# A change to a kernel

A Trainium2 kernel in Tile for eight cores. Each change is traced through the code before it is run; then its result is given, and at the end why.

## The reference

~~~python
import numpy as np
import jax
import jax.numpy as jnp
def _softmax(x, axis=-1):
    return jax.nn.softmax(x, axis=axis)
def _gelu(x):
    return jax.nn.gelu(x, approximate=True)
def _silu(x):
    return jax.nn.silu(x)
def _sigmoid(x):
    return jax.nn.sigmoid(x)
def _layernorm(x, axis=-1, eps=1e-05):
    m = jnp.mean(x, axis=axis, keepdims=True)
    v = jnp.var(x, axis=axis, keepdims=True)
    return (x - m) / jnp.sqrt(v + eps)
def _scatter_add(tgt, idx, src, axis=0):
    return tgt.at[idx].add(src)
def _segment_sum(src, seg, n):
    return jax.ops.segment_sum(src, seg, n)
kernel_name = 'mk_adj_ffn_d1_adj_r2_ceccd5'
def setup_float32(seed: int=0):
    np.random.seed(seed)
    _w = jnp.asarray
    def _rec_inputs():
        import jax
        import jax.numpy as jnp
        _gk = jax.random.key(0)
        x = -0.0002928 + 1 * jax.random.normal(jax.random.fold_in(_gk, 1), (16, 512, 128), jnp.float32)
        _a = jax.random.bernoulli(jax.random.fold_in(_gk, 2), 0.03125, (16, 512, 512))
        _a = jnp.logical_or(_a, jnp.swapaxes(_a, -1, -2))
        _a = jnp.logical_or(_a, jnp.eye(512, dtype=bool))
        _af = _a.astype(jnp.float32)
        _af = _af * jax.random.uniform(jax.random.fold_in(_gk, 3), (16, 512, 512), jnp.float32, 0.05, 1)
        adj = _af
        return (x, adj)
    x, adj = _rec_inputs()
    def _L0_gnn_setup():
        import jax, jax.numpy as jnp
        import numpy as np
        key = jax.random.key(0)
        k1, k2, k3, k4 = jax.random.split(key, 4)
        B, N, F_in, F_out = (8, 1024, 128, 128)
        x = jax.random.normal(k1, (B, N, F_in), dtype=jnp.float32)
        adj = jax.random.uniform(k2, (B, N, N), dtype=jnp.float32)
        stdv = 1.0 / np.sqrt(F_out)
        weight = jax.random.uniform(k3, (F_in, F_out), dtype=jnp.float32, minval=-stdv, maxval=stdv)
        bias = jax.random.uniform(k4, (F_out,), dtype=jnp.float32, minval=-stdv, maxval=stdv)
        return {'x': x, 'adj': adj, 'weight': weight, 'bias': bias}
    _L0_gnn_all = _L0_gnn_setup()
    _L0_gnn_in = {k: v for k, v in _L0_gnn_all.items() if k in ('weight', 'bias')}
    del _L0_gnn_all
    def _L0_ffn_setup():
        import jax, jax.numpy as jnp
        import numpy as np
        TOP_K = 2
        LN_EPS = 1e-05
        key = jax.random.key(0)
        ks = jax.random.split(key, 8)
        B, S, D, E, H = (16, 512, 128, 8, 512)
        x = jax.random.normal(ks[0], (B, S, D), dtype=jnp.float32)
        Wr = jax.random.normal(ks[1], (D, E), dtype=jnp.float32) * 0.1
        br = jnp.zeros((E,), dtype=jnp.float32)
        ln_g = jnp.ones((E, D), dtype=jnp.float32)
        ln_b = jnp.zeros((E, D), dtype=jnp.float32)
        W1 = jax.random.normal(ks[2], (E, D, H), dtype=jnp.float32) * (1.0 / np.sqrt(D))
        b1 = jnp.zeros((E, H), dtype=jnp.float32)
        W2 = jax.random.normal(ks[3], (E, H, D), dtype=jnp.float32) * (1.0 / np.sqrt(H))
        b2 = jnp.zeros((E, D), dtype=jnp.float32)
        return {'x': x, 'Wr': Wr, 'br': br, 'ln_g': ln_g, 'ln_b': ln_b, 'W1': W1, 'b1': b1, 'W2': W2, 'b2': b2}
    _L0_ffn_all = _L0_ffn_setup()
    _L0_ffn_in = {k: v for k, v in _L0_ffn_all.items() if k in ('Wr', 'br', 'ln_g', 'ln_b', 'W1', 'b1', 'W2', 'b2')}
    del _L0_ffn_all
    return {'x': x, 'adj': adj, 'L0_gnn_weight': _L0_gnn_in['weight'], 'L0_gnn_bias': _L0_gnn_in['bias'], 'L0_ffn_Wr': _L0_ffn_in['Wr'], 'L0_ffn_br': _L0_ffn_in['br'], 'L0_ffn_ln_g': _L0_ffn_in['ln_g'], 'L0_ffn_ln_b': _L0_ffn_in['ln_b'], 'L0_ffn_W1': _L0_ffn_in['W1'], 'L0_ffn_b1': _L0_ffn_in['b1'], 'L0_ffn_W2': _L0_ffn_in['W2'], 'L0_ffn_b2': _L0_ffn_in['b2']}
def reference_float32(x, adj, L0_gnn_weight, L0_gnn_bias, L0_ffn_Wr, L0_ffn_br, L0_ffn_ln_g, L0_ffn_ln_b, L0_ffn_W1, L0_ffn_b1, L0_ffn_W2, L0_ffn_b2):
    import jax
    import jax.numpy as jnp
    def _L0_gnn_ref(x, adj, weight, bias):
        import jax, jax.numpy as jnp
        import numpy as np
        support = jnp.einsum('bni,io->bno', x, weight)
        out = jnp.einsum('bnm,bmo->bno', adj, support)
        return out + bias
    def _L0_ffn_ref(x, Wr, br, ln_g, ln_b, W1, b1, W2, b2):
        import jax, jax.numpy as jnp
        import numpy as np
        TOP_K = 2
        LN_EPS = 1e-05
        B, S, D = x.shape
        N = B * S
        xt = x.reshape(N, D)
        logits = xt @ Wr + br
        probs = jax.nn.softmax(logits, axis=-1)
        top_p, top_idx = jax.lax.top_k(probs, TOP_K)
        weights = top_p / top_p.sum(axis=-1, keepdims=True)
        mu = xt.mean(axis=-1, keepdims=True)
        var = ((xt - mu) ** 2).mean(axis=-1, keepdims=True)
        xn = (xt - mu) * jax.lax.rsqrt(var + LN_EPS)
        xe = xn[None, :, :] * ln_g[:, None, :] + ln_b[:, None, :]
        h = jax.nn.gelu(jnp.einsum('end,edh->enh', xe, W1) + b1[:, None, :], approximate=False)
        y = jnp.einsum('enh,ehd->end', h, W2) + b2[:, None, :]
        y_tok = jnp.transpose(y, (1, 0, 2))
        sel = jnp.take_along_axis(y_tok, top_idx[:, :, None], axis=1)
        out = (weights[:, :, None] * sel).sum(axis=1)
        return out.reshape(B, S, D)
    x = x + _L0_gnn_ref(_layernorm(x, axis=-1), adj, L0_gnn_weight, L0_gnn_bias)
    x = x + _L0_ffn_ref(_layernorm(x, axis=-1), L0_ffn_Wr, L0_ffn_br, L0_ffn_ln_g, L0_ffn_ln_b, L0_ffn_W1, L0_ffn_b1, L0_ffn_W2, L0_ffn_b2)
    return x
_drawn_inputs = setup_float32
def setup_float32(seed=0):
    import zlib
    import numpy as np
    out = dict(_drawn_inputs(seed))
    spreads = {'L0_ffn_br': (0.0, 0.1),
     'L0_ffn_ln_g': (1.0, 0.2),
     'L0_ffn_ln_b': (0.0, 0.355),
     'L0_ffn_b1': (0.0, 0.357),
     'L0_ffn_b2': (0.0, 0.1)}
    factors = {}
    for name, (base, spread) in spreads.items():
        noise = np.random.default_rng([zlib.crc32(name.encode()), seed]).standard_normal(out[name].shape)
        drawn = base * np.exp(spread * noise) if base else spread * noise
        out[name] = jnp.asarray(drawn.astype(out[name].dtype))
    for name, factor in factors.items():
        out[name] = (out[name] * factor).astype(out[name].dtype)
    return out
def setup_inputs():
    return {k: jnp.asarray(v).astype(jnp.bfloat16) for k, v in setup_float32(0).items()}
def reference(**inputs):
    out = reference_float32(**{k: v.astype(jnp.float32) for k, v in inputs.items()})
    return jax.tree.map(lambda v: v.astype(jnp.bfloat16), out)
~~~

## The kernel

This version passes the check below.

~~~python
import numpy as np
import concourse.bass as bass
import concourse.tile as tile
from concourse import mybir
from concourse.replica_groups import get_cc_xor_peer_info
BF = mybir.dt.bfloat16
F32 = mybir.dt.float32
ALU = mybir.AluOpType
ACTF = mybir.ActivationFunctionType
AX = mybir.AxisListType
EPS = 1e-5
E, D, H, NT, NB = 8, 128, 512, 4, 2
def input_shard_spec():
    ax = ("core_a", "core_b", "hbm")
    return {"x": (ax, None, None), "adj": (ax, None, None)}
def bc(ap, dims):
    return bass.AP(tensor=ap.tensor, offset=ap.offset, ap=dims)
def kernel(tc, ins, outs):
    nc = tc.nc
    ins = {k: v[tuple(slice(None) for _ in v.shape)] for k, v in ins.items()}
    x, adj, out = ins["x"], ins["adj"], outs[0][:, :, :]
    ident_np = np.eye(128, dtype=np.float32)
    m_np = np.eye(128, dtype=np.float32)
    m_np[127, :] = -1.0
    m_np[:, 127] = 0.0
    ident_d = nc.inline_tensor(ident_np, name="ident_c")
    m_d = nc.inline_tensor(m_np, name="m_c")
    import contextlib
    with contextlib.ExitStack() as st:
        cp = st.enter_context(tc.sbuf_pool(name="cp", bufs=1))
        wk = st.enter_context(tc.sbuf_pool(name="wk", bufs=2))
        hp = st.enter_context(tc.sbuf_pool(name="hp", bufs=3))
        psA = st.enter_context(tc.psum_pool(name="psA", bufs=2))
        psH = st.enter_context(tc.psum_pool(name="psH", bufs=2))
        psY = st.enter_context(tc.psum_pool(name="psY", bufs=2))
        xA = cp.tile([128, NB, NT, D], BF, name="xA")
        adjT = [cp.tile([128, NT, 512], BF, name=f"adjT{b}") for b in range(NB)]
        xT = cp.tile([128, 1, NB * 512], BF, name="xT")
        WT = cp.tile([128, 1, D], BF, name="WT")
        xB = cp.tile([128, NB, NT, D], BF, name="xB")
        W = cp.tile([128, D], BF, name="W")
        Wr = cp.tile([128, E], BF, name="Wr")
        biasb = cp.tile([128, D], BF, name="biasb")
        biasc = cp.tile([128, 1], BF, name="biasc")
        brb = cp.tile([128, E], BF, name="brb")
        gT = cp.tile([128, E], BF, name="gT")
        bT = cp.tile([128, E], BF, name="bT")
        W1 = cp.tile([128, E, H], BF, name="W1")
        W2 = cp.tile([128, E, NT, D], BF, name="W2")
        b1p = cp.tile([128, E, H], BF, name="b1p")
        b2 = cp.tile([E, D], BF, name="b2")
        ident = cp.tile([128, 128], BF, name="ident")
        Mc = cp.tile([128, 128], BF, name="Mc")
        nc.sync.dma_start(out=xA[:, 0], in_=x[0].rearrange("(t p) d -> p t d", p=128))
        nc.scalar.dma_start(out=W[:], in_=ins["L0_gnn_weight"][:, :])
        nc.gpsimd.dma_start(out=ident[:], in_=ident_d[:])
        nc.gpsimd.dma_start(out=Mc[:], in_=m_d[:])
        nc.sync.dma_start_transpose(out=adjT[0][:], in_=adj[0])
        nc.sync.dma_start(out=xA[:, 1], in_=x[1].rearrange("(t p) d -> p t d", p=128))
        nc.sync.dma_start_transpose(out=WT[:], in_=ins["L0_gnn_weight"][:, :])
        nc.sync.dma_start_transpose(out=xT[:], in_=x.rearrange("b n d -> (b n) d"))
        nc.sync.dma_start_transpose(out=adjT[1][:], in_=adj[1])
        nc.scalar.dma_start(out=Wr[:], in_=ins["L0_ffn_Wr"][:, :])
        nc.scalar.dma_start(out=xB[:], in_=x.rearrange("b (p t) d -> p b t d", t=NT))
        bias = ins["L0_gnn_bias"]
        nc.gpsimd.dma_start(out=biasb[:], in_=bias[None, :].broadcast_to([128, D]))
        nc.gpsimd.dma_start(out=biasc[:], in_=bias[:, None])
        nc.gpsimd.dma_start(out=brb[:], in_=ins["L0_ffn_br"][None, :].broadcast_to([128, E]))
        with nc.allow_non_contiguous_dma("small transposed loads"):
            nc.gpsimd.dma_start(out=gT[:], in_=ins["L0_ffn_ln_g"].rearrange("e d -> d e"))
            nc.gpsimd.dma_start(out=bT[:], in_=ins["L0_ffn_ln_b"].rearrange("e d -> d e"))
        nc.gpsimd.dma_start(out=b2[:], in_=ins["L0_ffn_b2"][:, :])
        nc.scalar.dma_start(out=W1[:], in_=ins["L0_ffn_W1"].rearrange("e d h -> d e h"))
        nc.scalar.dma_start(out=W2[:], in_=ins["L0_ffn_W2"].rearrange("e (p c) d -> p e c d", c=NT))
        mhalf = cp.tile([128, NT], F32, name="mhalf")
        nc.gpsimd.memset(mhalf[:], -0.5)
        ones = cp.tile([128, 128], BF, name="ones")
        nc.gpsimd.memset(ones[:], 1.0)
        nc.gpsimd.memset(b1p[:], 0.0)
        nc.gpsimd.dma_start(out=b1p[127:128], in_=ins["L0_ffn_b1"][None, :, :])
        xn = [cp.tile([128, NT, D], BF, name=f"xn{b}") for b in range(NB)]
        for b in range(NB):
            nc.gpsimd.memset(xn[b][:, :, 127:128], 1.0)
        wwp = psA.tile([128, 32], F32, name="wwp", tag="pa")
        nc.tensor.matmul(wwp[:, 0:8], lhsT=WT[:, 0, :], rhs=Wr[:], start=True, stop=True)
        nc.tensor.matmul(wwp[:, 8:16], lhsT=ones[:], rhs=Wr[:], start=True, stop=True)
        nc.tensor.matmul(wwp[:, 16:24], lhsT=biasc[:, 0:1].broadcast_to([128, 128]), rhs=Wr[:], start=True, stop=True)
        wwh = cp.tile([128, E], BF, name="wwh")
        wwl = cp.tile([128, E], BF, name="wwl")
        cst = cp.tile([128, 16], F32, name="cst")
        nc.vector.tensor_copy(wwh[:], wwp[:, 0:8])
        nc.vector.tensor_tensor(wwl[:], wwp[:, 0:8], wwh[:], op=ALU.subtract)
        nc.vector.tensor_copy(cst[:], wwp[:, 8:24])
        W1f = cp.tile([128, E, NT, D], BF, name="W1f")
        L = cp.tile([128, E, 128], BF, name="L")
        def fold(e):
            nc.gpsimd.tensor_scalar(L[:, e, :], Mc[:], gT[:, e : e + 1], None, op0=ALU.mult)
            nc.gpsimd.tensor_copy(L[:, e, 127:128], bT[:, e : e + 1])
            ps = psY.tile([128, H], F32, name="fps", tag="py")
            nc.tensor.matmul(ps[:], lhsT=L[:, e, :], rhs=W1[:, e, :], start=True, stop=False)
            nc.tensor.matmul(ps[:], lhsT=ident[:], rhs=b1p[:, e, :], start=False, stop=True)
            nc.scalar.copy(W1f[:, e].rearrange("p c q -> p q c"), ps[:].rearrange("p (q c) -> p q c", c=NT))
        xb = cp.tile([128, NB, NT, D], F32, name="xb")
        nc.gpsimd.tensor_tensor(
            xb[:].rearrange("p b t d -> p (b t) d"), xB[:].rearrange("p b t d -> p (b t) d"),
            biasb[:].unsqueeze(1).broadcast_to([128, NB * NT, D]), op=ALU.add)
        def ln_stats(src_tiles):
            st_ = wk.tile([128, NT, 6], F32, name="bst")
            mv = wk.tile([128, NT, 2], F32, name="mv")
            for t in range(NT):
                nc.vector.bn_stats(st_[:, t], src_tiles(t))
            for t in range(NT):
                nc.vector.bn_aggr(mv[:, t], st_[:, t])
            r = wk.tile([128, NT], F32, name="r")
            ve = wk.tile([128, NT], F32, name="ve")
            nc.gpsimd.tensor_scalar(ve[:], mv[:, :, 1], EPS, None, op0=ALU.add)
            nc.gpsimd.tensor_tensor(r[:], ve[:], mhalf[:], op=ALU.pow)
            return mv, r
        x2 = [cp.tile([128, NT, D], F32, name=f"x2_{b}") for b in range(NB)]
        xnT = [cp.tile([128, 512], BF, name=f"xnT{b}") for b in range(NB)]
        G = [cp.tile([128, NT, E], F32, name=f"G{b}") for b in range(NB)]
        fin = [cp.tile([128, NT, D], BF, name=f"fin{b}") for b in range(NB)]
        acc = [cp.tile([128, NT, D], F32, name=f"acc{b}") for b in range(NB)]
        def phase_a(b):
            mv, r = ln_stats(lambda t: xA[:, b, t, :])
            xn0 = wk.tile([128, NT, D], BF, name="xn0")
            for t in range(NT):
                nc.vector.tensor_scalar(xn0[:, t], xA[:, b, t], mv[:, t, 0:1], r[:, t : t + 1],
                                        op0=ALU.subtract, op1=ALU.mult)
            zp = psA.tile([128, 512], F32, name="zp", tag="pa")
            for t in range(NT):
                nc.tensor.matmul(zp[:], lhsT=xn0[:, t], rhs=adjT[b][:, t, :], start=(t == 0), stop=(t == NT - 1))
            zT = wk.tile([128, 512], BF, name="zT")
            nc.vector.tensor_copy(zT[:], zp[:])
            zTv = zT[:].rearrange("p (q t) -> p t q", t=NT)
            xTv = xT[:, 0, b * 512 : (b + 1) * 512].rearrange("p (q t) -> p t q", t=NT)
            gp = psA.tile([128, NT, D], F32, name="gp", tag="pa")
            lg = psA.tile([128, NT, E], F32, name="lg", tag="pa")
            for t in range(NT):
                nc.tensor.matmul(gp[:, t], lhsT=zTv[:, t], rhs=W[:], start=True, stop=True)
            for t in range(NT):
                nc.tensor.matmul(lg[:, t], lhsT=zTv[:, t], rhs=wwh[:], start=True, stop=False)
                nc.tensor.matmul(lg[:, t], lhsT=zTv[:, t], rhs=wwl[:], start=False, stop=False)
                nc.tensor.matmul(lg[:, t], lhsT=xTv[:, t], rhs=Wr[:], start=False, stop=True)
            nc.vector.tensor_tensor(x2[b][:], gp[:], xb[:, b], op=ALU.add)
            mv2, r2 = ln_stats(lambda t: x2[b][:, t, :])
            u = wk.tile([128, NT], F32, name="u")
            nc.gpsimd.tensor_tensor(u[:], r2[:], r2[:], op=ALU.mult)
            nc.gpsimd.tensor_scalar(u[:], u[:], -EPS, 1.0 + EPS, op0=ALU.mult, op1=ALU.add)
            nc.gpsimd.tensor_tensor(u[:], u[:], mhalf[:], op=ALU.pow)
            nc.gpsimd.tensor_tensor(u[:], u[:], r2[:], op=ALU.mult)
            for t in range(NT):
                nc.vector.tensor_scalar(xn[b][:, t, 0:127], x2[b][:, t, 0:127], mv2[:, t, 0:1], u[:, t : t + 1],
                                        op0=ALU.subtract, op1=ALU.mult)
            rl = wk.tile([128, NT, E], F32, name="rl")
            t1 = wk.tile([128, NT, E], F32, name="t1")
            nc.vector.tensor_tensor(rl[:], lg[:], cst[:, 8:16].unsqueeze(1).broadcast_to([128, NT, E]), op=ALU.add)
            nc.vector.tensor_tensor(t1[:], cst[:, 0:8].unsqueeze(1).broadcast_to([128, NT, E]),
                                    mv2[:, :, 0:1].broadcast_to([128, NT, E]), op=ALU.mult)
            nc.vector.tensor_tensor(rl[:], rl[:], t1[:], op=ALU.subtract)
            nc.vector.tensor_tensor(rl[:], rl[:], r2[:].unsqueeze(2).broadcast_to([128, NT, E]), op=ALU.mult)
            nc.vector.tensor_tensor(rl[:], rl[:], brb[:].unsqueeze(1).broadcast_to([128, NT, E]), op=ALU.add)
            m8 = wk.tile([128, NT, 8], F32, name="m8")
            for t in range(NT):
                nc.vector.max(m8[:, t], rl[:, t])
            d12 = wk.tile([128, NT], F32, name="d12")
            nc.vector.tensor_tensor(d12[:], m8[:, :, 0], m8[:, :, 1], op=ALU.subtract)
            w12 = wk.tile([128, NT, 2], F32, name="w12")
            nc.scalar.activation(w12[:, :, 0], d12[:], ACTF.Tanh, scale=0.5)
            nc.scalar.activation(w12[:, :, 1], d12[:], ACTF.Tanh, scale=-0.5)
            nc.vector.tensor_scalar(w12[:], w12[:], 0.5, 0.5, op0=ALU.mult, op1=ALU.add)
            e1 = wk.tile([128, NT, E], F32, name="e1")
            e2 = wk.tile([128, NT, E], F32, name="e2")
            for k, ek in ((0, e1), (1, e2)):
                nc.vector.tensor_tensor(ek[:], rl[:], m8[:, :, k : k + 1].broadcast_to([128, NT, E]), op=ALU.is_equal)
                nc.vector.tensor_tensor(ek[:], ek[:], w12[:, :, k : k + 1].broadcast_to([128, NT, E]), op=ALU.mult)
            nc.vector.tensor_tensor(G[b][:], e1[:], e2[:], op=ALU.add)
            tp = psA.tile([128, 512], BF, name="tp", tag="pa")
            for t in range(NT):
                nc.tensor.transpose(tp[:, t * 128 : (t + 1) * 128], xn[b][:, t, :], ident[:])
            nc.vector.tensor_copy(xnT[b][:], tp[:])
            Gb = wk.tile([128, NT, E], BF, name="Gb")
            nc.gpsimd.tensor_copy(Gb[:], G[b][:])
            gtp = psA.tile([E, 512], BF, name="gtp", tag="pa")
            for t in range(NT):
                nc.tensor.transpose(gtp[:, t * 128 : (t + 1) * 128], Gb[:, t, :], ident[:])
            GT = wk.tile([E, 512], BF, name="GT")
            nc.vector.tensor_copy(GT[:], gtp[:])
            b2p = psA.tile([128, NT, D], F32, name="b2p", tag="pa")
            for t in range(NT):
                nc.tensor.matmul(b2p[:, t], lhsT=GT[:, t * 128 : (t + 1) * 128], rhs=b2[:], start=True, stop=True)
            nc.vector.tensor_tensor(acc[b][:], b2p[:], x2[b][:], op=ALU.add)
        def ffn(b, e):
            hs = []
            for hh in range(2):
                hps = psH.tile([128, 2, 512], F32, name="hps")
                for c in range(2):
                    nc.tensor.matmul(hps[:, c], lhsT=W1f[:, e, hh * 2 + c], rhs=xnT[b][:], start=True, stop=True)
                h = hp.tile([128, 2, 512], BF, name="h")
                nc.scalar.activation(h[:], hps[:], ACTF.Gelu)
                hs.append(h)
            yp = psY.tile([128, NT, D], F32, name="yp", tag="py")
            for t in range(NT):
                for c in range(NT):
                    nc.tensor.matmul(yp[:, t], lhsT=hs[c // 2][:, c % 2, t * 128 : (t + 1) * 128], rhs=W2[:, e, c],
                                     start=(c == 0), stop=(c == NT - 1))
            for t in range(NT):
                dst = fin[b] if e == E - 1 else acc[b]
                nc.vector.scalar_tensor_tensor(dst[:, t], yp[:, t], G[b][:, t, e : e + 1], acc[b][:, t],
                                               op0=ALU.mult, op1=ALU.add)
        recv = [cp.tile([128, 7, NT, D], BF, name=f"recv{b}") for b in range(NB)]
        for e in range(E):
            fold(e)
        phase_a(0)
        phase_a(1)
        for b in range(NB):
            for e in range(E):
                ffn(b, e)
        for b in range(NB):
            nc.gpsimd.memset(recv[b][:], 0.0)
        ov = out.rearrange("(r b) (p t) d -> b p r (t d)", b=NB, t=NT)
        with tc.collective(replica_groups=[list(range(8))], shared_outs=[r[:] for r in recv], sems=NB) as cc:
            for b in range(NB):
                for arm in tc.SwitchCoreId([mybir.EngineType.Pool], n=512):
                    rank = arm.logical % 8
                    if rank != 0:
                        peer = get_cc_xor_peer_info(arm.logical, rank, node_id_4=arm.node_id_4)
                        cc.remote_dma(recv[b][:, rank - 1], fin[b][:], remote_sem=cc.sems[b], pid=peer.peer_pid,
                                      routing_id=peer.peer_routing_id, dma_engine_mask=peer.peer_dma_mask)
                    else:
                        tot = 0
                        cc.wait_entry_barrier(synchronizes=[recv[b][:]])
                        for r in range(1, 8):
                            pr = get_cc_xor_peer_info(arm.logical, r, node_id_4=arm.node_id_4)
                            tot += bin(pr.peer_dma_mask).count("1")
                        cc.wait_inc(cc.sems[b], tot, acquire=[recv[b][:]])
                nc.sync.dma_start(out=ov[b][:, 0, :], in_=fin[b][:].rearrange("p t d -> p (t d)"))
                nc.sync.dma_start(out=ov[b][:, 1:8, :], in_=recv[b][:].rearrange("p r t d -> p r (t d)"))
~~~

## The check

Each version is built for the chip and then run in the instruction-level simulator with its race detector on. The run must end, and the outputs must be finite and agree with the reference within bounds. A version can fail by a data race, a semaphore race, a deadlock, NaN or inf, wrong values, a read of memory that it has not written, or a refusal by the build. The simulator fills memory that was never written with NaN and refuses most reads of bytes that still belong to an earlier tile. Tile gives a tile its slot at its first write; tiles of one tag take their slots in the order in which the code first writes them, while other ready work may be reordered; a deadlock over slots is found when the kernel is built. The race detector takes semaphore waits and drains, with what follows from them, as order. Queue order serves between TensorE's matmuls and transposes, except in the row-tile case below; on another engine it does not order a compute instruction's write after an earlier compute instruction's read, whatever the distance. It also counts as data races, when nothing orders them, two engines on one PSUM bank and 32-partition quadrant, reads included; two matmuls from different row tiles of one tiling mode into one bank and quadrant; and two Pool instructions in which different Q7 cores both read or both write the same 16 partitions, the cores being counted from each operand's start partition. A wait on an engine's compute instruction covers its earlier compute instructions. Most reads of SBUF or PSUM bytes last written under another tensor's name are refused, padding included.

## Change 1, to the kernel above

~~~diff
--- before.py
+++ after.py
@@ -1,3 +1,5 @@
+import contextlib
+import ml_dtypes
 import numpy as np
 import concourse.bass as bass
 import concourse.tile as tile
@@ -5,234 +7,327 @@
 from concourse.replica_groups import get_cc_xor_peer_info
 BF = mybir.dt.bfloat16
 F32 = mybir.dt.float32
+I32 = mybir.dt.int32
 ALU = mybir.AluOpType
 ACTF = mybir.ActivationFunctionType
-AX = mybir.AxisListType
+ENG = mybir.EngineType
 EPS = 1e-5
 E, D, H, NT, NB = 8, 128, 512, 4, 2
+MAGIC = 0x5F3759DF
 def input_shard_spec():
     ax = ("core_a", "core_b", "hbm")
     return {"x": (ax, None, None), "adj": (ax, None, None)}
-def bc(ap, dims):
-    return bass.AP(tensor=ap.tensor, offset=ap.offset, ap=dims)
 def kernel(tc, ins, outs):
     nc = tc.nc
     ins = {k: v[tuple(slice(None) for _ in v.shape)] for k, v in ins.items()}
     x, adj, out = ins["x"], ins["adj"], outs[0][:, :, :]
-    ident_np = np.eye(128, dtype=np.float32)
-    m_np = np.eye(128, dtype=np.float32)
-    m_np[127, :] = -1.0
-    m_np[:, 127] = 0.0
-    ident_d = nc.inline_tensor(ident_np, name="ident_c")
-    m_d = nc.inline_tensor(m_np, name="m_c")
-    import contextlib
+    c_np = np.zeros((128, 256), dtype=np.float32)
+    c_np[:, :128] = np.eye(128)
+    c_np[:, 128:] = np.eye(128)
+    c_np[127, 128:] = -1.0
+    c_np[:, 255] = 0.0
+    c_d = nc.inline_tensor(c_np.astype(ml_dtypes.bfloat16), name="const_c")
     with contextlib.ExitStack() as st:
         cp = st.enter_context(tc.sbuf_pool(name="cp", bufs=1))
         wk = st.enter_context(tc.sbuf_pool(name="wk", bufs=2))
         hp = st.enter_context(tc.sbuf_pool(name="hp", bufs=3))
-        psA = st.enter_context(tc.psum_pool(name="psA", bufs=2))
+        psX = st.enter_context(tc.psum_pool(name="psX", bufs=1))
+        psZ = st.enter_context(tc.psum_pool(name="psZ", bufs=1))
         psH = st.enter_context(tc.psum_pool(name="psH", bufs=2))
         psY = st.enter_context(tc.psum_pool(name="psY", bufs=2))
-        xA = cp.tile([128, NB, NT, D], BF, name="xA")
-        adjT = [cp.tile([128, NT, 512], BF, name=f"adjT{b}") for b in range(NB)]
-        xT = cp.tile([128, 1, NB * 512], BF, name="xT")
-        WT = cp.tile([128, 1, D], BF, name="WT")
-        xB = cp.tile([128, NB, NT, D], BF, name="xB")
-        W = cp.tile([128, D], BF, name="W")
-        Wr = cp.tile([128, E], BF, name="Wr")
-        biasb = cp.tile([128, D], BF, name="biasb")
-        biasc = cp.tile([128, 1], BF, name="biasc")
-        brb = cp.tile([128, E], BF, name="brb")
-        gT = cp.tile([128, E], BF, name="gT")
-        bT = cp.tile([128, E], BF, name="bT")
-        W1 = cp.tile([128, E, H], BF, name="W1")
-        W2 = cp.tile([128, E, NT, D], BF, name="W2")
-        b1p = cp.tile([128, E, H], BF, name="b1p")
-        b2 = cp.tile([E, D], BF, name="b2")
-        ident = cp.tile([128, 128], BF, name="ident")
-        Mc = cp.tile([128, 128], BF, name="Mc")
-        nc.sync.dma_start(out=xA[:, 0], in_=x[0].rearrange("(t p) d -> p t d", p=128))
+        def T(name, shape, dt=BF):
+            return cp.tile(shape, dt, name=name)
+        xA = [T(f"xA{b}", [128, NT, D]) for b in range(NB)]
+        adjT = [T(f"adjT{b}", [128, NT, 512]) for b in range(NB)]
+        xT = T("xT", [128, 1, NB * 512])
+        W, Wr, WT = T("W", [128, D]), T("Wr", [128, E]), T("WT", [128, D])
+        cst_c = T("cst_c", [128, 256])
+        ident, Mc = cst_c[:, 0:128], cst_c[:, 128:256]
+        pack, packT = T("pack", [128, 128]), T("packT", [128, 33])
+        selr = T("selr", [128, 128])
+        brb = T("brb", [128, E])
+        W1, W2 = T("W1", [128, E, H]), T("W2", [128, E, NT, D])
+        b1, b2 = T("b1", [E, H]), T("b2", [E, D])
+        sel = T("sel", [E, E, 128])
+        L, W1f = T("L", [128, E, 128]), T("W1f", [128, E, NT, D])
+        wwh, wwl, cst = T("wwh", [128, E]), T("wwl", [128, E]), T("cst", [128, 16], F32)
+        ones = T("ones", [128, 128])
+        xn0 = [T(f"xn0_{b}", [128, NT, D]) for b in range(NB)]
+        xn = [T(f"xn{b}", [128, NT, D]) for b in range(NB)]
+        zT = [T(f"zT{b}", [128, 512]) for b in range(NB)]
+        xnT = [T(f"xnT{b}", [128, 512]) for b in range(NB)]
+        G = [T(f"G{b}", [128, NT, E], F32) for b in range(NB)]
+        Gb = [T(f"Gb{b}", [128, NT, E]) for b in range(NB)]
+        GT = [T(f"GT{b}", [E, 512]) for b in range(NB)]
+        acc = [T(f"acc{b}", [128, NT, D], F32) for b in range(NB)]
+        pieces = [(0, 0, 4), (1, 0, 2), (1, 2, 2)]
+        fin = [T(f"fin{i}", [128, n, D]) for i, (b, t0, n) in enumerate(pieces)]
+        recv = [T(f"recv{i}", [128, 7, n, D]) for i, (b, t0, n) in enumerate(pieces)]
+        warm = T("warm", [128, 8], F32)
+        V, P, A, PE = nc.vector, nc.gpsimd, nc.scalar, nc.tensor
+        man = tc.manual_schedule(engines={ENG.PE, ENG.Activation, ENG.DVE, ENG.Pool, ENG.SP})
+        man.__enter__()
+        w1v = ins["L0_ffn_W1"].rearrange("e d h -> d e h")
+        w2v = ins["L0_ffn_W2"].rearrange("e (p c) d -> p e c d", c=NT)
+        nc.sync.dma_start(out=xA[0][:], in_=x[0].rearrange("(t p) d -> p t d", p=128))
+        nc.sync.dma_start_transpose(out=adjT[0][:], in_=adj[0])
+        nc.sync.dma_start_transpose(out=xT[:], in_=x.rearrange("b n d -> (b n) d"))
+        nc.sync.dma_start(out=W1[:, 0:2], in_=w1v[:, 0:2])
+        nc.sync.dma_start(out=xA[1][:], in_=x[1].rearrange("(t p) d -> p t d", p=128))
+        nc.sync.dma_start(out=W1[:, 2:4], in_=w1v[:, 2:4])
+        nc.sync.dma_start(out=W2[:, 0:2], in_=w2v[:, 0:2])
+        nc.sync.dma_start_transpose(out=adjT[1][:], in_=adj[1])
+        nc.sync.dma_start(out=W1[:, 4:6], in_=w1v[:, 4:6])
+        nc.sync.dma_start(out=W2[:, 2:4], in_=w2v[:, 2:4])
+        nc.sync.dma_start(out=W1[:, 6:8], in_=w1v[:, 6:8])
+        nc.sync.dma_start(out=W2[:, 4:8], in_=w2v[:, 4:8])
+        P.memset(pack[:], 0.0)
+        nc.scalar.dma_start(out=cst_c[:], in_=c_d[:])
         nc.scalar.dma_start(out=W[:], in_=ins["L0_gnn_weight"][:, :])
-        nc.gpsimd.dma_start(out=ident[:], in_=ident_d[:])
-        nc.gpsimd.dma_start(out=Mc[:], in_=m_d[:])
-        nc.sync.dma_start_transpose(out=adjT[0][:], in_=adj[0])
-        nc.sync.dma_start(out=xA[:, 1], in_=x[1].rearrange("(t p) d -> p t d", p=128))
-        nc.sync.dma_start_transpose(out=WT[:], in_=ins["L0_gnn_weight"][:, :])
-        nc.sync.dma_start_transpose(out=xT[:], in_=x.rearrange("b n d -> (b n) d"))
-        nc.sync.dma_start_transpose(out=adjT[1][:], in_=adj[1])
         nc.scalar.dma_start(out=Wr[:], in_=ins["L0_ffn_Wr"][:, :])
-        nc.scalar.dma_start(out=xB[:], in_=x.rearrange("b (p t) d -> p b t d", t=NT))
-        bias = ins["L0_gnn_bias"]
-        nc.gpsimd.dma_start(out=biasb[:], in_=bias[None, :].broadcast_to([128, D]))
-        nc.gpsimd.dma_start(out=biasc[:], in_=bias[:, None])
-        nc.gpsimd.dma_start(out=brb[:], in_=ins["L0_ffn_br"][None, :].broadcast_to([128, E]))
-        with nc.allow_non_contiguous_dma("small transposed loads"):
-            nc.gpsimd.dma_start(out=gT[:], in_=ins["L0_ffn_ln_g"].rearrange("e d -> d e"))
-            nc.gpsimd.dma_start(out=bT[:], in_=ins["L0_ffn_ln_b"].rearrange("e d -> d e"))
-        nc.gpsimd.dma_start(out=b2[:], in_=ins["L0_ffn_b2"][:, :])
-        nc.scalar.dma_start(out=W1[:], in_=ins["L0_ffn_W1"].rearrange("e d h -> d e h"))
-        nc.scalar.dma_start(out=W2[:], in_=ins["L0_ffn_W2"].rearrange("e (p c) d -> p e c d", c=NT))
-        mhalf = cp.tile([128, NT], F32, name="mhalf")
-        nc.gpsimd.memset(mhalf[:], -0.5)
-        ones = cp.tile([128, 128], BF, name="ones")
-        nc.gpsimd.memset(ones[:], 1.0)
-        nc.gpsimd.memset(b1p[:], 0.0)
-        nc.gpsimd.dma_start(out=b1p[127:128], in_=ins["L0_ffn_b1"][None, :, :])
-        xn = [cp.tile([128, NT, D], BF, name=f"xn{b}") for b in range(NB)]
+        P.dma_start(out=pack[0:8], in_=ins["L0_ffn_ln_g"][:, :])
+        P.dma_start(out=pack[8:16], in_=ins["L0_ffn_ln_b"][:, :])
+        P.dma_start(out=pack[32:33], in_=ins["L0_gnn_bias"][None, :])
+        P.dma_start(out=b1[:], in_=ins["L0_ffn_b1"][:, :])
+        P.dma_start(out=brb[:], in_=ins["L0_ffn_br"][None, :].broadcast_to([128, E]))
+        P.dma_start(out=b2[:], in_=ins["L0_ffn_b2"][:, :])
+        V.memset(warm[:], 0.0)
+        V.memset(selr[:], 0.0)
+        V.memset(selr[32:33], 1.0)
+        V.memset(ones[:], 1.0)
+        V.memset(sel[:], 0.0)
         for b in range(NB):
-            nc.gpsimd.memset(xn[b][:, :, 127:128], 1.0)
-        wwp = psA.tile([128, 32], F32, name="wwp", tag="pa")
-        nc.tensor.matmul(wwp[:, 0:8], lhsT=WT[:, 0, :], rhs=Wr[:], start=True, stop=True)
-        nc.tensor.matmul(wwp[:, 8:16], lhsT=ones[:], rhs=Wr[:], start=True, stop=True)
-        nc.tensor.matmul(wwp[:, 16:24], lhsT=biasc[:, 0:1].broadcast_to([128, 128]), rhs=Wr[:], start=True, stop=True)
-        wwh = cp.tile([128, E], BF, name="wwh")
-        wwl = cp.tile([128, E], BF, name="wwl")
-        cst = cp.tile([128, 16], F32, name="cst")
-        nc.vector.tensor_copy(wwh[:], wwp[:, 0:8])
-        nc.vector.tensor_tensor(wwl[:], wwp[:, 0:8], wwh[:], op=ALU.subtract)
-        nc.vector.tensor_copy(cst[:], wwp[:, 8:24])
-        W1f = cp.tile([128, E, NT, D], BF, name="W1f")
-        L = cp.tile([128, E, 128], BF, name="L")
-        def fold(e):
-            nc.gpsimd.tensor_scalar(L[:, e, :], Mc[:], gT[:, e : e + 1], None, op0=ALU.mult)
-            nc.gpsimd.tensor_copy(L[:, e, 127:128], bT[:, e : e + 1])
-            ps = psY.tile([128, H], F32, name="fps", tag="py")
-            nc.tensor.matmul(ps[:], lhsT=L[:, e, :], rhs=W1[:, e, :], start=True, stop=False)
-            nc.tensor.matmul(ps[:], lhsT=ident[:], rhs=b1p[:, e, :], start=False, stop=True)
-            nc.scalar.copy(W1f[:, e].rearrange("p c q -> p q c"), ps[:].rearrange("p (q c) -> p q c", c=NT))
-        xb = cp.tile([128, NB, NT, D], F32, name="xb")
-        nc.gpsimd.tensor_tensor(
-            xb[:].rearrange("p b t d -> p (b t) d"), xB[:].rearrange("p b t d -> p (b t) d"),
-            biasb[:].unsqueeze(1).broadcast_to([128, NB * NT, D]), op=ALU.add)
-        def ln_stats(src_tiles):
-            st_ = wk.tile([128, NT, 6], F32, name="bst")
-            mv = wk.tile([128, NT, 2], F32, name="mv")
-            for t in range(NT):
-                nc.vector.bn_stats(st_[:, t], src_tiles(t))
-            for t in range(NT):
-                nc.vector.bn_aggr(mv[:, t], st_[:, t])
-            r = wk.tile([128, NT], F32, name="r")
-            ve = wk.tile([128, NT], F32, name="ve")
-            nc.gpsimd.tensor_scalar(ve[:], mv[:, :, 1], EPS, None, op0=ALU.add)
-            nc.gpsimd.tensor_tensor(r[:], ve[:], mhalf[:], op=ALU.pow)
-            return mv, r
-        x2 = [cp.tile([128, NT, D], F32, name=f"x2_{b}") for b in range(NB)]
-        xnT = [cp.tile([128, 512], BF, name=f"xnT{b}") for b in range(NB)]
-        G = [cp.tile([128, NT, E], F32, name=f"G{b}") for b in range(NB)]
-        fin = [cp.tile([128, NT, D], BF, name=f"fin{b}") for b in range(NB)]
-        acc = [cp.tile([128, NT, D], F32, name=f"acc{b}") for b in range(NB)]
-        def phase_a(b):
-            mv, r = ln_stats(lambda t: xA[:, b, t, :])
-            xn0 = wk.tile([128, NT, D], BF, name="xn0")
-            for t in range(NT):
-                nc.vector.tensor_scalar(xn0[:, t], xA[:, b, t], mv[:, t, 0:1], r[:, t : t + 1],
-                                        op0=ALU.subtract, op1=ALU.mult)
-            zp = psA.tile([128, 512], F32, name="zp", tag="pa")
-            for t in range(NT):
-                nc.tensor.matmul(zp[:], lhsT=xn0[:, t], rhs=adjT[b][:, t, :], start=(t == 0), stop=(t == NT - 1))
-            zT = wk.tile([128, 512], BF, name="zT")
-            nc.vector.tensor_copy(zT[:], zp[:])
-            zTv = zT[:].rearrange("p (q t) -> p t q", t=NT)
+            V.memset(xn[b][:, :, 127:128], 1.0)
+        A.activation(warm[:], warm[:], ACTF.Gelu)
+        def bn(mv, src):
+            s6 = wk.tile([128, NT, 6], F32, name="s6")
+            for t in range(NT):
+                V.bn_stats(s6[:, t], src(t))
+                V.bn_aggr(mv[:, t], s6[:, t])
+        def newton(y, vv, n):
+            nh = wk.tile([128, 8], F32, name="nh")
+            ib = wk.tile([128, 8], I32, name="ib")
+            s = wk.tile([128, 8], F32, name="ns")
+            V.tensor_scalar(ib[:, :n], vv[:, :n].bitcast(I32), 1, None, op0=ALU.logical_shift_right)
+            V.tensor_scalar(y[:, :n].bitcast(I32), ib[:, :n], -1, MAGIC, op0=ALU.mult, op1=ALU.add)
+            V.tensor_scalar(nh[:, :n], vv[:, :n], -0.5, None, op0=ALU.mult)
+            for _ in range(2):
+                V.tensor_tensor(s[:, :n], y[:, :n], nh[:, :n], op=ALU.mult)
+                V.tensor_tensor(s[:, :n], s[:, :n], y[:, :n], op=ALU.mult)
+                V.scalar_tensor_tensor(y[:, :n], s[:, :n], 1.5, y[:, :n], op0=ALU.add, op1=ALU.mult)
+        mv1 = [T(f"mv1_{b}", [128, NT, 2], F32) for b in range(NB)]
+        mv2 = [T(f"mv2_{b}", [128, NT, 2], F32) for b in range(NB)]
+        y1 = [T(f"y1_{b}", [128, 8], F32) for b in range(NB)]
+        y2 = [T(f"y2_{b}", [128, 8], F32) for b in range(NB)]
+        def ln1_newton(b):
+            vv = wk.tile([128, 8], F32, name="vv")
+            V.tensor_scalar(vv[:, 0:4], mv1[b][:, :, 1], EPS, None, op0=ALU.add)
+            newton(y1[b], vv, 4)
+        def ln1_apply(b, eng, ts=range(NT)):
+            for t in ts:
+                eng.tensor_scalar(xn0[b][:, t], xA[b][:, t], mv1[b][:, t, 0:1], y1[b][:, t : t + 1],
+                                  op0=ALU.subtract, op1=ALU.mult)
+        def zmm(b):
+            zp = psZ.tile([128, 512], F32, name="zp", tag="pz")
+            for t in range(NT):
+                PE.matmul(zp[:], lhsT=xn0[b][:, t], rhs=adjT[b][:, t, :], start=(t == 0), stop=(t == NT - 1))
+            return zp
+        def gnn(b):
+            zTv = zT[b][:].rearrange("p (q t) -> p t q", t=NT)
             xTv = xT[:, 0, b * 512 : (b + 1) * 512].rearrange("p (q t) -> p t q", t=NT)
-            gp = psA.tile([128, NT, D], F32, name="gp", tag="pa")
-            lg = psA.tile([128, NT, E], F32, name="lg", tag="pa")
-            for t in range(NT):
-                nc.tensor.matmul(gp[:, t], lhsT=zTv[:, t], rhs=W[:], start=True, stop=True)
-            for t in range(NT):
-                nc.tensor.matmul(lg[:, t], lhsT=zTv[:, t], rhs=wwh[:], start=True, stop=False)
-                nc.tensor.matmul(lg[:, t], lhsT=zTv[:, t], rhs=wwl[:], start=False, stop=False)
-                nc.tensor.matmul(lg[:, t], lhsT=xTv[:, t], rhs=Wr[:], start=False, stop=True)
-            nc.vector.tensor_tensor(x2[b][:], gp[:], xb[:, b], op=ALU.add)
-            mv2, r2 = ln_stats(lambda t: x2[b][:, t, :])
-            u = wk.tile([128, NT], F32, name="u")
-            nc.gpsimd.tensor_tensor(u[:], r2[:], r2[:], op=ALU.mult)
-            nc.gpsimd.tensor_scalar(u[:], u[:], -EPS, 1.0 + EPS, op0=ALU.mult, op1=ALU.add)
-            nc.gpsimd.tensor_tensor(u[:], u[:], mhalf[:], op=ALU.pow)
-            nc.gpsimd.tensor_tensor(u[:], u[:], r2[:], op=ALU.mult)
-            for t in range(NT):
-                nc.vector.tensor_scalar(xn[b][:, t, 0:127], x2[b][:, t, 0:127], mv2[:, t, 0:1], u[:, t : t + 1],
-                                        op0=ALU.subtract, op1=ALU.mult)
+            gp = psX.tile([128, NT, D], F32, name="gp")
+            lg = psZ.tile([128, NT, E], F32, name="lg", tag="pz")
+            PE.matmul(gp[:], lhsT=selr[:], rhs=pack[:].unsqueeze(1).broadcast_to([128, NT, D]), start=True, stop=False, skip_group_check=True)
+            for t in range(NT):
+                PE.matmul(gp[:, t], lhsT=xTv[:, t], rhs=ident, start=False, stop=False, skip_group_check=True)
+                PE.matmul(gp[:, t], lhsT=zTv[:, t], rhs=W[:], start=False, stop=True, skip_group_check=True)
+            for t in range(NT):
+                PE.matmul(lg[:, t], lhsT=zTv[:, t], rhs=wwh[:], start=True, stop=False)
+                PE.matmul(lg[:, t], lhsT=zTv[:, t], rhs=wwl[:], start=False, stop=False)
+                PE.matmul(lg[:, t], lhsT=xTv[:, t], rhs=Wr[:], start=False, stop=True)
+            return gp, lg
+        def ln2_newton(b):
+            vv = wk.tile([128, 8], F32, name="vv")
+            V.tensor_scalar(vv[:, 0:4], mv2[b][:, :, 1], EPS, None, op0=ALU.add)
+            V.tensor_scalar(vv[:, 4:8], mv2[b][:, :, 1], 1.0 + EPS, EPS * EPS, op0=ALU.mult, op1=ALU.add)
+            newton(y2[b], vv, 8)
+        def ln2_apply(b, gp):
+            for t in range(NT):
+                V.tensor_scalar(xn[b][:, t, 0:127], gp[:, t, 0:127], mv2[b][:, t, 0:1], y2[b][:, 4 + t : 5 + t],
+                                op0=ALU.subtract, op1=ALU.mult)
+        def xn_transpose(b):
+            tp = psZ.tile([128, 512], BF, name="tp", tag="pz")
+            for t in range(NT):
+                PE.transpose(tp[:, t * 128 : (t + 1) * 128], xn[b][:, t, :], ident)
+            V.tensor_copy(xnT[b][:], tp[:])
+        def logits(b, lg):
             rl = wk.tile([128, NT, E], F32, name="rl")
+            V.tensor_tensor(rl[:], lg[:], cst[:, 8:16].unsqueeze(1).broadcast_to([128, NT, E]), op=ALU.add)
+            return rl
+        def routing(b, rl, eng):
             t1 = wk.tile([128, NT, E], F32, name="t1")
-            nc.vector.tensor_tensor(rl[:], lg[:], cst[:, 8:16].unsqueeze(1).broadcast_to([128, NT, E]), op=ALU.add)
-            nc.vector.tensor_tensor(t1[:], cst[:, 0:8].unsqueeze(1).broadcast_to([128, NT, E]),
-                                    mv2[:, :, 0:1].broadcast_to([128, NT, E]), op=ALU.mult)
-            nc.vector.tensor_tensor(rl[:], rl[:], t1[:], op=ALU.subtract)
-            nc.vector.tensor_tensor(rl[:], rl[:], r2[:].unsqueeze(2).broadcast_to([128, NT, E]), op=ALU.mult)
-            nc.vector.tensor_tensor(rl[:], rl[:], brb[:].unsqueeze(1).broadcast_to([128, NT, E]), op=ALU.add)
+            eng.tensor_tensor(t1[:], cst[:, 0:8].unsqueeze(1).broadcast_to([128, NT, E]),
+                              mv2[b][:, :, 0:1].broadcast_to([128, NT, E]), op=ALU.mult)
+            eng.tensor_tensor(rl[:], rl[:], t1[:], op=ALU.subtract)
+            eng.tensor_tensor(rl[:], rl[:], y2[b][:, 0:4].unsqueeze(2).broadcast_to([128, NT, E]), op=ALU.mult)
+            eng.tensor_tensor(rl[:], rl[:], brb[:].unsqueeze(1).broadcast_to([128, NT, E]), op=ALU.add)
             m8 = wk.tile([128, NT, 8], F32, name="m8")
             for t in range(NT):
-                nc.vector.max(m8[:, t], rl[:, t])
+                V.max(m8[:, t], rl[:, t])
             d12 = wk.tile([128, NT], F32, name="d12")
-            nc.vector.tensor_tensor(d12[:], m8[:, :, 0], m8[:, :, 1], op=ALU.subtract)
+            eng.tensor_tensor(d12[:], m8[:, :, 0], m8[:, :, 1], op=ALU.subtract)
             w12 = wk.tile([128, NT, 2], F32, name="w12")
-            nc.scalar.activation(w12[:, :, 0], d12[:], ACTF.Tanh, scale=0.5)
-            nc.scalar.activation(w12[:, :, 1], d12[:], ACTF.Tanh, scale=-0.5)
-            nc.vector.tensor_scalar(w12[:], w12[:], 0.5, 0.5, op0=ALU.mult, op1=ALU.add)
+            A.activation(w12[:, :, 0], d12[:], ACTF.Tanh, scale=0.5)
+            A.activation(w12[:, :, 1], d12[:], ACTF.Tanh, scale=-0.5)
             e1 = wk.tile([128, NT, E], F32, name="e1")
             e2 = wk.tile([128, NT, E], F32, name="e2")
             for k, ek in ((0, e1), (1, e2)):
-                nc.vector.tensor_tensor(ek[:], rl[:], m8[:, :, k : k + 1].broadcast_to([128, NT, E]), op=ALU.is_equal)
-                nc.vector.tensor_tensor(ek[:], ek[:], w12[:, :, k : k + 1].broadcast_to([128, NT, E]), op=ALU.mult)
-            nc.vector.tensor_tensor(G[b][:], e1[:], e2[:], op=ALU.add)
-            tp = psA.tile([128, 512], BF, name="tp", tag="pa")
-            for t in range(NT):
-                nc.tensor.transpose(tp[:, t * 128 : (t + 1) * 128], xn[b][:, t, :], ident[:])
-            nc.vector.tensor_copy(xnT[b][:], tp[:])
-            Gb = wk.tile([128, NT, E], BF, name="Gb")
-            nc.gpsimd.tensor_copy(Gb[:], G[b][:])
-            gtp = psA.tile([E, 512], BF, name="gtp", tag="pa")
-            for t in range(NT):
-                nc.tensor.transpose(gtp[:, t * 128 : (t + 1) * 128], Gb[:, t, :], ident[:])
-            GT = wk.tile([E, 512], BF, name="GT")
-            nc.vector.tensor_copy(GT[:], gtp[:])
-            b2p = psA.tile([128, NT, D], F32, name="b2p", tag="pa")
-            for t in range(NT):
-                nc.tensor.matmul(b2p[:, t], lhsT=GT[:, t * 128 : (t + 1) * 128], rhs=b2[:], start=True, stop=True)
-            nc.vector.tensor_tensor(acc[b][:], b2p[:], x2[b][:], op=ALU.add)
-        def ffn(b, e):
-            hs = []
-            for hh in range(2):
-                hps = psH.tile([128, 2, 512], F32, name="hps")
-                for c in range(2):
-                    nc.tensor.matmul(hps[:, c], lhsT=W1f[:, e, hh * 2 + c], rhs=xnT[b][:], start=True, stop=True)
-                h = hp.tile([128, 2, 512], BF, name="h")
-                nc.scalar.activation(h[:], hps[:], ACTF.Gelu)
-                hs.append(h)
-            yp = psY.tile([128, NT, D], F32, name="yp", tag="py")
-            for t in range(NT):
+                V.tensor_tensor(ek[:], rl[:], m8[:, :, k : k + 1].broadcast_to([128, NT, E]), op=ALU.is_equal)
+            eng.tensor_scalar(w12[:], w12[:], 0.5, 0.5, op0=ALU.mult, op1=ALU.add)
+            for k, ek in ((0, e1), (1, e2)):
+                eng.tensor_tensor(ek[:], ek[:], w12[:, :, k : k + 1].broadcast_to([128, NT, E]), op=ALU.mult)
+            eng.tensor_tensor(G[b][:], e1[:], e2[:], op=ALU.add)
+            eng.tensor_copy(Gb[b][:], G[b][:])
+        def gate_T(b):
+            gtp = psZ.tile([E, 512], BF, name="gtp", tag="pz")
+            for t in range(NT):
+                PE.transpose(gtp[:, t * 128 : (t + 1) * 128], Gb[b][:, t, :], ident)
+            V.tensor_copy(GT[b][:], gtp[:])
+        def b2_acc(b, gp):
+            for t in range(NT):
+                PE.matmul(gp[:, t], lhsT=GT[b][:, t * 128 : (t + 1) * 128], rhs=b2[:], start=False, stop=True,
+                          skip_group_check=True)
+            A.copy(acc[b][:], gp[:])
+        def fold(e):
+            ps = psY.tile([128, H], F32, name="fps", tag="py")
+            PE.matmul(ps[:], lhsT=L[:, e, :], rhs=W1[:, e, :], start=True, stop=False)
+            PE.matmul(ps[:], lhsT=sel[:, e, :], rhs=b1[:], start=False, stop=True)
+            A.copy(W1f[:, e].rearrange("p c q -> p q c"), ps[:].rearrange("p (q c) -> p q c", c=NT))
+        hs = {}
+        def Hs(b, e, g):
+            hps = psH.tile([128, NT, 256], F32, name="hps")
+            for c in range(NT):
+                PE.matmul(hps[:, c], lhsT=W1f[:, e, c], rhs=xnT[b][:, g * 256 : (g + 1) * 256], start=True, stop=True)
+            h = hp.tile([128, NT, 256], BF, name="h")
+            A.activation(h[:], hps[:], ACTF.Gelu)
+            hs[b, e, g] = h
+        def Ys(b, e, g):
+            h = hs.pop((b, e, g))
+            yp = psY.tile([128, 2, D], F32, name="yp", tag="py")
+            for t in range(2):
                 for c in range(NT):
-                    nc.tensor.matmul(yp[:, t], lhsT=hs[c // 2][:, c % 2, t * 128 : (t + 1) * 128], rhs=W2[:, e, c],
-                                     start=(c == 0), stop=(c == NT - 1))
-            for t in range(NT):
-                dst = fin[b] if e == E - 1 else acc[b]
-                nc.vector.scalar_tensor_tensor(dst[:, t], yp[:, t], G[b][:, t, e : e + 1], acc[b][:, t],
-                                               op0=ALU.mult, op1=ALU.add)
-        recv = [cp.tile([128, 7, NT, D], BF, name=f"recv{b}") for b in range(NB)]
-        for e in range(E):
+                    PE.matmul(yp[:, t], lhsT=h[:, c, t * 128 : (t + 1) * 128], rhs=W2[:, e, c],
+                              start=(c == 0), stop=(c == NT - 1))
+            return yp
+        def comb(b, e, g, yp):
+            for t in range(2):
+                tt = 2 * g + t
+                if e == E - 1:
+                    dst = fin[0][:, tt] if b == 0 else fin[1 + g][:, t]
+                else:
+                    dst = acc[b][:, tt]
+                V.scalar_tensor_tensor(dst, yp[:, t], G[b][:, tt, e : e + 1], acc[b][:, tt], op0=ALU.mult, op1=ALU.add)
+        bn(mv1[0], lambda t: xA[0][:, t])
+        ln1_newton(0)
+        ln1_apply(0, V)
+        pkT = psY.tile([128, 128], BF, name="pkT", tag="py")
+        PE.transpose(pkT[:], pack[:], ident)
+        A.copy(packT[:], pkT[:, 0:33])
+        wtp = psY.tile([128, 128], BF, name="wtp", tag="py")
+        PE.transpose(wtp[:], W[:], ident)
+        A.copy(WT[:], wtp[:])
+        for e in range(0, E, 2):
+            P.tensor_tensor(L[:, e : e + 2], Mc.unsqueeze(1).broadcast_to([128, 2, 128]),
+                            packT[:, e : e + 2].unsqueeze(2).broadcast_to([128, 2, 128]), op=ALU.mult)
+            P.tensor_copy(L[:, e : e + 2, 127], packT[:, 8 + e : 10 + e])
+            if e == 0:
+                P.tensor_copy(sel[:, :, 127], ident[0:8, 0:8])
+        wwp = psY.tile([128, 32], F32, name="wwp", tag="py")
+        PE.matmul(wwp[:, 0:8], lhsT=WT[:], rhs=Wr[:], start=True, stop=True)
+        PE.matmul(wwp[:, 8:16], lhsT=ones[:], rhs=Wr[:], start=True, stop=True)
+        PE.matmul(wwp[:, 16:24], lhsT=packT[:, 32:33].broadcast_to([128, 128]), rhs=Wr[:], start=True, stop=True)
+        V.tensor_copy(wwh[:], wwp[:, 0:8])
+        V.tensor_tensor(wwl[:], wwp[:, 0:8], wwh[:], op=ALU.subtract)
+        V.tensor_copy(cst[:], wwp[:, 8:24])
+        zp = zmm(0)
+        V.tensor_copy(zT[0][:, 0:256], zp[:, 0:256])
+        A.copy(zT[0][:, 256:512], zp[:, 256:512])
+        gp, lg = gnn(0)
+        bn(mv2[0], lambda t: gp[:, t])
+        rl = logits(0, lg)
+        ln2_newton(0)
+        ln2_apply(0, gp)
+        for e in range(3):
             fold(e)
-        phase_a(0)
-        phase_a(1)
-        for b in range(NB):
-            for e in range(E):
-                ffn(b, e)
-        for b in range(NB):
-            nc.gpsimd.memset(recv[b][:], 0.0)
-        ov = out.rearrange("(r b) (p t) d -> b p r (t d)", b=NB, t=NT)
-        with tc.collective(replica_groups=[list(range(8))], shared_outs=[r[:] for r in recv], sems=NB) as cc:
-            for b in range(NB):
-                for arm in tc.SwitchCoreId([mybir.EngineType.Pool], n=512):
+        xn_transpose(0)
+        for i in range(3):
+            P.memset(recv[i][:].bitcast(F32), 0.0)
+        routing(0, rl, V)
+        steps = [(0, e, g) for e in range(E) for g in range(2)] + [(1, e, g) for g in range(2) for e in range(E)]
+        st1 = {}
+        def weave(i):
+            if i == 0:
+                gate_T(0)
+                b2_acc(0, gp)
+            if i == 1:
+                fold(3)
+                bn(mv1[1], lambda t: xA[1][:, t])
+            if i == 2:
+                ln1_newton(1)
+                ln1_apply(1, P)
+            if i == 3:
+                fold(4)
+            if i == 4:
+                zp1 = zmm(1)
+                A.copy(zT[1][:], zp1[:])
+                fold(5)
+            if i == 5:
+                st1["gp"], st1["lg"] = gnn(1)
+            if i == 6:
+                st1["rl"] = logits(1, st1["lg"])
+                bn(mv2[1], lambda t: st1["gp"][:, t])
+                fold(6)
+            if i == 7:
+                ln2_newton(1)
+            if i == 8:
+                ln2_apply(1, st1["gp"])
+                fold(7)
+            if i == 9:
+                xn_transpose(1)
+                routing(1, st1["rl"], P)
+            if i == 12:
+                gate_T(1)
+                b2_acc(1, st1["gp"])
+        n = len(steps)
+        Hs(*steps[0])
+        for i in range(n):
+            if i + 1 < n:
+                Hs(*steps[i + 1])
+            if i == 0:
+                yp = Ys(*steps[i])
+                weave(i)
+                comb(*steps[i], yp)
+            else:
+                weave(i)
+                yp = Ys(*steps[i])
+                comb(*steps[i], yp)
+        man.__exit__(None, None, None)
+        ov = out.rearrange("(r b) (p t) d -> b p r t d", b=NB, t=NT)
+        with tc.collective(replica_groups=[list(range(8))], shared_outs=[r[:] for r in recv], sems=3) as cc:
+            for i, (b, t0, nt) in enumerate(pieces):
+                for arm in tc.SwitchCoreId([ENG.Pool], n=512):
                     rank = arm.logical % 8
                     if rank != 0:
                         peer = get_cc_xor_peer_info(arm.logical, rank, node_id_4=arm.node_id_4)
-                        cc.remote_dma(recv[b][:, rank - 1], fin[b][:], remote_sem=cc.sems[b], pid=peer.peer_pid,
+                        cc.remote_dma(recv[i][:, rank - 1], fin[i][:], remote_sem=cc.sems[i], pid=peer.peer_pid,
                                       routing_id=peer.peer_routing_id, dma_engine_mask=peer.peer_dma_mask)
                     else:
                         tot = 0
-                        cc.wait_entry_barrier(synchronizes=[recv[b][:]])
+                        cc.wait_entry_barrier(synchronizes=[recv[i][:]])
                         for r in range(1, 8):
                             pr = get_cc_xor_peer_info(arm.logical, r, node_id_4=arm.node_id_4)
                             tot += bin(pr.peer_dma_mask).count("1")
-                        cc.wait_inc(cc.sems[b], tot, acquire=[recv[b][:]])
-                nc.sync.dma_start(out=ov[b][:, 0, :], in_=fin[b][:].rearrange("p t d -> p (t d)"))
-                nc.sync.dma_start(out=ov[b][:, 1:8, :], in_=recv[b][:].rearrange("p r t d -> p r (t d)"))
+                        cc.wait_inc(cc.sems[i], tot, acquire=[recv[i][:]])
+                nc.sync.dma_start(out=ov[b][:, 0, t0 : t0 + nt, :], in_=fin[i][:])
+                nc.sync.dma_start(out=ov[b][:, 1:8, t0 : t0 + nt, :].rearrange("p r t d -> p r (t d)"),
+                                  in_=recv[i][:].rearrange("p r t d -> p r (t d)"))
~~~

### Trace

1. The hunks, in order.
   - Header: `I32`, `ENG`, `MAGIC` and `ml_dtypes` are added, `bc` goes. One bf16 constant `c_d` [128,256] replaces two fp32 ones.
   - Pools: psA goes. psX and psZ (one slot each) join psH and psY (two each).
   - Tiles: `pack`, `packT`, `selr`, `sel`, `cst_c` replace `gT`, `bT`, `biasb`, `biasc`, `b1p`, `xB`, `xb`. `fin` and `recv` become three pieces.
   - `tc.manual_schedule` covers all five engines. DMAs are split and re-queued.
   - Rsqrt moves from Pool `pow` to an integer seed with two Newton steps on VectorE.
   - `gp` gathers x, bias, zW and later b2 in PSUM.
   - FFN works on 256-token halves, with folds and batch 1 woven in.
   - The collective has three pieces and `sems=3`.

2. PSUM space. `gp` is 4·128·4 = 2048 B, one bank. The largest psZ tile is 2048 B, one bank. `hps` is 4·256·4 = 4096 B, two banks, twice: four. psY is two. The total is 8 of 8 banks, so it fits. Each `hps[:, c]` is 1 KiB, so no matmul crosses a bank. SBUF is dominated by W1, W2 and W1f (8 KiB each), recv (14 KiB) and adjT (8 KiB), far below the limit.

3. Slots in program order: can one-slot psZ close a cycle? The writes run `zp`, `lg`, `tp`, `gtp`, then the batch 1 set. `zp` is read by the two zT copies before `lg`. `lg` is read by `logits(0, lg)` before `xn_transpose(0)`. `tp` is copied before `gtp` in weave 0. For batch 1, `zp1` is read at i=4, `lg` written at 5 and read at 6, `tp` at 9, `gtp` at 12. Each last reader is printed before the next first write. psX: gp of batch 0 is last read by `A.copy(acc[b][:], gp[:])` at i=0, and the next write comes at i=5. psY: at i=0 one `yp` is live and the weave takes no py. At i=1 `comb` of step 0 came earlier, so `fps` and `yp` fit. `h` has two live of three. Program order is a feasible order, so no slot cycle is found.

4. Fold timing. For batch 0, step i is e = i//2, and `Hs(i+1)` is issued before `weave(i)`. Expert 3 is first used by Hs(6), issued at i=5; fold(3) is at 1. Expert 4: issued at 7, folded at 3. Expert 5: 9 against 4. Expert 6: 11 against 6. Expert 7: 13 against 8. Batch 1 starts with Hs(16) at i=15; xnT[1] is written at 9 and acc[1] at 12. All come after their writers.

5. Two engines on one bank. `V.tensor_copy(zT[0][:, 0:256], zp[:, 0:256])` and `A.copy(zT[0][:, 256:512], zp[:, 256:512])` read one bank. Could they collide? The columns are disjoint, yet the Trainium skill's PSUM page counts reads against reads. Tile, however, serializes any same-bank pair of two engines within a tensor, and both operands are `zp`. The manual schedule fixes order; nothing printed says it drops dependencies. The pair is ordered, with some dependence on that mode.

6. Accumulation in `gp`. `PE.matmul(gp[:], lhsT=selr[:], ...start=True` clears the bank's bits and writes all 512 columns. Later matmuls use start=False. Does another start clear these bits before b2 is added? `lg`, `tp` and `gtp` lie in psZ, `fps` and `yp` in psY, `hps` in psH: other banks. VectorE reads do not change bits, as the Trainium skill's PSUM page says, and a synchronised mid-group read is allowed there. So b2 adds onto x+bias+zW, and acc equals the old b2p + x2. The write over `gp` after its reads by bn and ln2_apply follows data: the gate transposes need routing, later on VectorE, and Tile also tracks the overlap.

7. The K=8 matmul in `fold`: `lhsT=sel[:, e, :], rhs=b1[:]` follows a K=128 matmul into one bank. Is that two row tiles of one mode? Both start at row 0. A 128-row operand and an 8-row operand, if tiled at all, are not two row tiles of one mode, and the K=8 operands here start at partition 0. The same holds for b2 into gp. Queue order serves.

8. Algebra of constants. `selr` is one only at row 32 and `pack` row 32 is the GNN bias, so the product puts bias in every row. `pack` rows 0–7 and 8–15 hold g and b, the remaining rows come from the memset; after the transpose `packT[:, e]` is g, `packT[:, 8+e]` is b, and column 32 is bias. All 33 columns are written from `pkT`. L is Mc times g with column 127 replaced by b. `sel[k,e,127] = (k==e)` adds b1[e] to row 127 only, which the old ident·b1p did. The rest of `sel` and `selr` is memset in full. The W transpose gives the old DMA result.

9. Rsqrt. Shifted bits of v=1 are 532676608; the fp32 multiply-add gives about 1.0648e9, rounded by tens of units, harmless for a seed within about 3.5%. Two steps `y(1.5−0.5vy²)` bring it near 5e-6. For the second norm, the old r2·(1+EPS−EPS·r2²)^−0.5 equals rsqrt(v(1+EPS)+EPS²), the new columns 4–7. `ln2_apply` uses `4 + t`, routing uses 0:4. For n=4, columns 4–7 of `vv` and `y1` are never read.

10. Engine legality. Pool operands, among them L, sel, recv, xn0 and routing tiles, are all SBUF. Every Pool operand starts at partition 0, so the Q7 cores' partitions agree. VectorE takes at most one PSUM tensor: `lg` with `cst`, `wwp` with `wwh`, `yp` with acc. DMA casts are gone because `c_d` is bf16, so the scalar queue is legal. All DMA transposes are issued from SP, one stream.

11. Uninitialised reads: `warm` is memset before Gelu; `xn` column 127 is memset and 0:127 written by ln2_apply. `recv` is fully memset through the F32 view before the collective.

12. Collective. Piece 1 is batch 1 tokens 0–1 and piece 2 tokens 2–3. `fin[1 + g][:, t]` with tt=2g+t matches `ov[b][:, 0, t0 : t0 + nt, :]`. t and d merge because the t slice is contiguous with d. Each piece has its own `cc.sems[i]`, remote DMA, barrier and acquire. No shared count was introduced.

13. Forecast. No certain fault was found. The riskiest access is the split read of `zp` by VectorE and ScalarE, closed by Tile's same-bank serialization within a tensor; next is b2 added late to `gp`, closed by the one start over all 512 columns in a bank that is gp's alone. What remains is how the manual schedule behaves, which the printed lines do not show failing. The version is expected to pass.

Verdict before the run: it passes the check (chance of passing: 77 in 100).

### Result

The version passed the check.

## Why change 1 passed

A near version gave wrong values:

~~~text
AssertionError: relative error 8.361835e-01 > 2e-2
assert 0.8361834588555249 < 0.02
~~~

From that version to this one:

~~~diff
--- before.py
+++ after.py
@@ -138,8 +138,8 @@
             gp = psX.tile([128, NT, D], F32, name="gp")
             lg = psZ.tile([128, NT, E], F32, name="lg", tag="pz")
-            for t in range(NT):
-                PE.matmul(gp[:, t], lhsT=selr[:], rhs=pack[:], start=True, stop=False)
-                PE.matmul(gp[:, t], lhsT=xTv[:, t], rhs=ident, start=False, stop=False)
-                PE.matmul(gp[:, t], lhsT=zTv[:, t], rhs=W[:], start=False, stop=True)
+            PE.matmul(gp[:], lhsT=selr[:], rhs=pack[:].unsqueeze(1).broadcast_to([128, NT, D]), start=True, stop=False, skip_group_check=True)
+            for t in range(NT):
+                PE.matmul(gp[:, t], lhsT=xTv[:, t], rhs=ident, start=False, stop=False, skip_group_check=True)
+                PE.matmul(gp[:, t], lhsT=zTv[:, t], rhs=W[:], start=False, stop=True, skip_group_check=True)
             for t in range(NT):
                 PE.matmul(lg[:, t], lhsT=zTv[:, t], rhs=wwh[:], start=True, stop=False)
~~~

The easiest place to break was the bias and residual sum that now accumulates in `gp`, with b2 added much later by `start=False` matmuls. On trn2 a start flag clears the written bits of the whole 2 KiB bank on the quadrants written, not only of the columns addressed (the Trainium skill, PSUM page).

`gp` is [128, 4, 128] fp32, 2048 bytes, one bank. The passing version starts that bank once: `PE.matmul(gp[:], lhsT=selr[:], rhs=pack[:].unsqueeze(1).broadcast_to([128, NT, D]), start=True`. It writes all 512 columns and sets every bit, so the x, zW and b2 products all add.

The near version put `start=True` inside the loop over t. Each start for t = 1, 2, 3 cleared the bits of the earlier slices. Their data survived for the norm, but the later b2 matmul on slices 0 to 2 found clear bits and overwrote x + bias + zW with b2 alone. Only slice 3 kept its sum. `A.copy(acc[b][:], gp[:])` then carried the loss into the output, which fits `relative error 8.361835e-01 > 2e-2`. The message names no tile; the attribution follows from the differing lines and the bank rule. The original kernel was protected because b2 went to its own `b2p` and was added to `x2[b]` on VectorE.

The trace in hindsight. The forecast was right. Step 6 decided it: one start over 512 columns, and no other start in that bank before b2. The recount agrees: 4·128·4 = 2048 bytes, 8 banks in all. Step 6 noted that the later matmuls into `gp` use start=False and that other tiles' starts fall in other banks, but did not say why the four slices need a single start, although the rule it cites gives that. Steps 5 and 13 rested on Tile still tracking dependencies under `tc.manual_schedule`, which is not printed; the pass settles for the simulator that the split `zp` read is ordered, and step 13 ranked that above the `gp` sum, where the near version failed.

To carry over. When a PSUM tile is kept open so that a later matmul can add to it, check that no start flag falls in that bank and quadrant after the first, even for another slice of the same tile.
